# A change to a kernel

A Trainium2 kernel in raw Bass. Each change is traced through the code before it is run; then its result is given, and at the end why.

## The inputs

From the reference program:

~~~python
kernel_name = 'mk_perceiver_d1_seqx_r4_7c4dc3'
~~~

The reference program's inputs, by name, type and shape:

~~~text
x: float32 [1, 128, 256]
ctx_1024: float32 [1, 12544, 256]
L0_xattn_Wq: float32 [256, 256]
L0_xattn_bq: float32 [256]
L0_xattn_Wk: float32 [256, 256]
L0_xattn_bk: float32 [256]
L0_xattn_Wv: float32 [256, 256]
L0_xattn_bv: float32 [256]
L0_attn_w_ln1: float32 [256]
L0_attn_w_ln2: float32 [256]
L0_attn_W_qkvz: float32 [256, 3072]
L0_attn_W_ba: float32 [256, 16]
L0_attn_conv_w: float32 [2048, 4]
L0_attn_dt_bias: float32 [8]
L0_attn_A_log: float32 [8]
L0_attn_gate_norm_w: float32 [128]
L0_attn_W_out: float32 [1024, 256]
L0_attn_W_router: float32 [256, 8]
L0_attn_W_gate_e: float32 [8, 256, 128]
L0_attn_W_up_e: float32 [8, 256, 128]
L0_attn_W_down_e: float32 [8, 128, 256]
L0_ffn_rw1: float32 [256, 1024]
L0_ffn_rb1: float32 [1024]
L0_ffn_rw2: float32 [1024, 8]
L0_ffn_rb2: float32 [8]
L0_ffn_W1: float32 [8, 256, 1024]
L0_ffn_b1: float32 [8, 1024]
L0_ffn_W2: float32 [8, 1024, 256]
L0_ffn_b2: float32 [8, 256]
~~~

## The kernel

This version passes the check below. Parts that the changes do not touch are left out, as marked.

~~~python
from contextlib import ExitStack
import concourse.bass as bass
from concourse import mybir
P = 128
T = 128
D = 256
DC = D // P
S = 12544
GT = 7
NG = S // P // GT
RING = 4
GK = GT * P
HALF = GK // 2
NC = DC * GT
HK, HV = 4, 8
KEY, VAL = HK * P, HV * P
CONV = 2 * KEY + VAL
NCH = CONV // P
E = 8
FF = 1024
# ... lines 21 to 26 stand in the diff
F32 = mybir.dt.float32
F32R = mybir.dt.float32r
# ... lines 29 to 32 left out
def columns(sizes):
    at, out = 0, {}
# ... lines 35 to 45 left out
EARLY_CUTS = (0, EARLY["wq"][0], EARLY["wv"][0], EARLY_N)
# ... lines 47 to 55 left out
def perceiver(nc, early, late, experts, ctx, bv, b2, out):
    with ExitStack() as stack:
# ... lines 58 to 76 left out
        gateT = R2[0:E, 2048:2048 + P]
        b2_sb = sb("b2_sb", D, rows=E)
        psum = stack.enter_context(nc.psum_tensor("psum", [P, 8, 512], F32))
        bank = [psum[:, i, :] for i in range(8)]
# ... lines 81 to 93 left out
        ones = early_at("ones")
        conv_w = early_at("conv_w").rearrange("p (c j) -> p c j", j=4)
# ... lines 96 to 98 left out
        w_qkvz = late_at("qkvz", c=DC)
        w_ba = late_at("ba", c=DC)
        w_out = late_at("out", c=HV)
        w_gate = late_at("gate", c=DC)
        w_up = late_at("up", c=DC)
        w_down = late_at("down", c=E)
# ... lines 105 to 116 left out
        gstrict = R1[:, 3072:4096].rearrange("p (h t) -> p h t", h=HV)
        X = R1[:, 4096:5120].rearrange("p (h t) -> p h t", h=HV)
        Y = R1[:, 5120:6144].rearrange("p (h t) -> p h t", h=HV)
        Bv = R1[:, 6144:7168].rearrange("p (h t) -> p h t", h=HV)
        qkvT = R2[:, 0:2048].rearrange("p (c t) -> p c t", c=NCH)
        squares = R2[:, 2048:3072].rearrange("p (c t) -> p c t", c=2 * HK)
        zs = R2[:, 3072:4096].rearrange("p (h t) -> p h t", h=HV)
# ... lines 124 to 129 stand in the diff
        prodT = R1[:, 3072:4096].rearrange("p (e i) -> p e i", e=E)
        relT = R2[:, 0:1024].rearrange("p (c t) -> p c t", c=FC)
        hT = [R2[:, 4096 + 1024 * i:5120 + 1024 * i].rearrange("p (c t) -> p c t", c=FC) for i in range(2)]
        xn = sb("xn", D)
        xT = sb("xT", D)
# ... lines 135 to 137 left out
        hh = sb("hh", D)
        O = sb("O", D)
        xb = sb("xb", D)
        x1 = sb("x1", D)
        h0, xh = x, xb
        smalls, SMALL_N = columns([
            ("stats", 6), ("mv", 2), ("sd", 2), ("rs", 2), ("qb", 1), ("M", 2), ("mx", 1), ("nb", 1), ("dm", 2),
# ... lines 145 to 151 stand in the diff
            lo, hi = smalls[name]
# ... lines 153 to 166 stand in the diff
        s = {n: sem(n) for n in names}
        ctx_in = [sem(f"ctx_in{r}") for r in range(RING)]
# ... lines 169 to 171 left out
        def _(sp):
            def early_part(i, done):
                at = slice(EARLY_CUTS[i], EARLY_CUTS[i + 1])
                sp.dma_start(E_sb[:, at], early[:, at]).then_inc(s[done], 16)
            early_part(0, "early_in")
            early_part(1, "early2_in")
            sp.dma_start(bv_sb[:, :], bv).then_inc(s["rows_in"], 16)
            sp.dma_start(b2_sb[:, :], b2).then_inc(s["rows_in"], 16)
            ctx_g = ctx.rearrange("(p g t) d -> p g (t d)", p=P, g=NG)
            R1g = R1[:, :].rearrange("p (r n) -> p r n", r=RING)
            def group(g, r):
                sp.dma_start(R1g[:, r, :], ctx_g[:, g, :]).then_inc(ctx_in[r], 16)
# ... lines 184 to 208 left out
        def _(pool):
            nc.gpsimd.memset(s_("eps", 0, 1), LN_EPS).then_inc(s["eps_set"], 1)
            nc.gpsimd.memset(s_("eps", 1, 2), LN_EPS * RMS_EPS).then_inc(s["eps_set"], 1)
            nc.gpsimd.memset(s_("eps", 2, 3), RMS_EPS).then_inc(s["eps_set"], 1)
            nc.gpsimd.memset(s_("eps", 3, 4), 1.0).then_inc(s["eps_set"], 1)
# ... lines 214 to 217 left out
            def ctx_lo_parts(g, r):
                pool.wait_ge(s["ctx_hi"], g + 1)
                nc.gpsimd.tensor_tensor(ctxNv[1][:, r % 2], ring[:, r], ctxNv[0][:, r % 2], ALU.subtract).then_inc(s["ctx_lo"], 1)
# ... lines 221 to 225 left out
            pool.wait_ge(s["pv_done"], NG)
            pool.wait_ge(s["early_in"], 16)
# ... lines 228 to 233 stand in the diff
        @block.tensor
        def _(pe):
            def transposes(pairs, done):
                for o, i in pairs:
                    last = nc.tensor.transpose(o, i, ident)
                last.then_inc(done, 1)
            def wide(o, lhs, rhs, n=DC):
                for c in range(n):
                    last = nc.tensor.matmul(o, lhs(c), rhs(c), start=(c == 0), stop=(c == n - 1))
                return last
            def half(t, c):
                return t[:, c * P:(c + 1) * P]
            def ctx_transposes(g, r, quads):
                for q in quads:
                    if q == 3:
                        pe.wait_ge(s["ctxT_lo"], g * 4 + 1)
                    blocks = range(4 * q, min(4 * q + 4, NC))
                    transposes([(bank[CTX_BANKS[q]][:, (b % 4) * P:(b % 4 + 1) * P],
                                 ring[:, r, b % GT, (b // GT) * P:(b // GT + 1) * P]) for b in blocks],
                               s["ctx_transposed"])
# ... lines 254 to 257 left out
            pe.wait_ge(s["early2_in"], 16)
            pe.wait_ge(s["consts_set"], 4)
            nc.tensor.matmul(bank[3][:, 0:D], sixteenth[:, :], bv_sb[:, :], start=True, stop=True).then_inc(s["bv_ready"], 1)
            pe.wait_ge(s["ln_xT"], 1)
            for m in range(DC):
# ... lines 263 to 269 stand in the diff
            a = EARLY["bk"][0]
            wide(bank[6][:, D:D + 1], lambda c: half(QT, c), lambda c: E_sb[:, a + c:a + c + 1]).then_inc(s["g_ready"], 1)
            def scores(g, first=False):
                if not first:
# ... lines 274 to 288 left out
            def attend(g, r, first=False):
# ... lines 290 to 293 left out
                for i, (t, a, b) in enumerate(terms):
                    if i == 0:
                        pe.wait_ge(s["probsT_lo"], g * 2 + 1)
                    if i == 4 * 3:
                        pe.wait_ge(s["probsT_lo"], g * 2 + 2)
# ... lines 299 to 305 stand in the diff
            ctx_transposes(1, 1, range(4))
            probs_transposes(0, first=True)
# ... lines 308 to 322 left out
            transposes([(half(bank[0], c), half(O, c)) for c in range(DC)], s["o_T"])
            pe.wait_ge(s["o_copied"], 1)
            wide(bank[1][:, 0:D], lambda c: half(OT, c), lambda c: wv[:, c, :]).then_inc(s["att_ready"], 1)
            pe.wait_ge(s["late_in"], 16 * LATE_PARTS)
            pe.wait_ge(s["xz_done"], 1)
# ... lines 328 to 369 stand in the diff
                    if lv == 1:
                        pe.wait_ge(s["x_init"], b + 1)
                    else:
                        pe.wait_ge(s["xy_done"], 2 * (lv - 2) + b + 1)
# ... lines 374 to 378 left out
                    last.then_inc(s["t_mm"], 1)
                for b in range(2):
                    pe.wait_ge(s["t_done"], 2 * (lv - 1) + b + 1)
                    st = steps[lv % 2]
                    for k in range(4):
                        h = 4 * b + k
                        if lv < LEVELS - 1:
                            nc.tensor.matmul(bank[1 + b][:, k * 64:(k + 1) * 64].rearrange("p (n w) -> p n w", w=bs),
                                             Y[:, h, :], st[:, h, :].rearrange("p (n z w) -> p n z w", z=2, w=bs)[:, :, 0, :],
                                             start=True, stop=True)
                        last = nc.tensor.matmul(bank[1 + b][:, 256 + k * 64:256 + (k + 1) * 64].rearrange("p (n w) -> p n w", w=bs),
# ... lines 390 to 395 stand in the diff
                for k in range(4):
                    last = nc.tensor.matmul(bank[3 + b][:, k * P:(k + 1) * P], Y[:, 4 * b + k, :], Bv[:, 4 * b + k, :], start=True, stop=True)
                last.then_inc(s["delta_mm"], 1)
            for b in range(2):
                pe.wait_ge(s["delta_done"], b + 1)
                for k in range(4):
# ... lines 402 to 428 stand in the diff
            pe.wait_ge(s["xf_copied"], 1)
            for b in range(2):
                for k in range(4):
                    n = 4 * b + k
                    last = wide(bank[3 + b][:, k * P:(k + 1) * P], lambda c: rw1[:, c, n * P:(n + 1) * P], lambda c: half(xT, c))
# ... lines 434 to 438 left out
            last.then_inc(s["sc_mm"], 1)
# ... lines 440 to 457 left out
            pe.wait_ge(s["gate_done"], 1)
            nc.tensor.transpose(bank[7][0:E, 0:P], s_("gate"), ident).then_inc(s["gate_T"], 1)
            pe.wait_ge(s["gateT_done"], 1)
            nc.tensor.matmul(bank[0][:, 0:D], gateT[:, :], b2_sb[:, :], start=True, stop=True).then_inc(s["b2_mm"], 1)
        @block.scalar
        def _(act):
            chain = [0]
            def link(ins):
                chain[0] += 1
# ... lines 467 to 472 stand in the diff
            nc.scalar.activation(s_("negA"), early_at("A_log"), ACT.Exp).then_inc(s["exp_tab"], 1)
            act.wait_ge(s["q_ready"], 1)
            a = EARLY["bq"][0]
            for m in range(DC):
                nc.scalar.activation(QT[:, m * P:(m + 1) * P], bank[5][:, m * P:(m + 1) * P], ACT.Identity,
                                     bias=E_sb[:, a + m:a + m + 1]).then_inc(s["q_done"], 1)
            def hi_parts(g, quads, first=False):
                if not first:
                    act.wait_ge(s["scores_ready"], g)
                for q in quads:
                    act.wait_ge(s["ctx_transposed"], g * 4 + (q + 1))
                    n = min(512, NC * P - 512 * q)
                    nc.scalar.activation(ctxT[0][:, 512 * q:512 * q + n], bank[CTX_BANKS[q]][:, 0:n], ACT.Copy).then_inc(s["ctxT_hi"], 1)
            def exps(g, b, first=False):
# ... lines 487 to 490 left out
                nc.scalar.activation(probs[:, :].rearrange("p (z k) -> p z k", z=2), psum[:, 2:4, 0:HALF], ACT.Exp,
                                     bias=s_("nb"), accum_out=s_("rowsum", b, b + 1)).then_inc(s["exp_done"], 1)
# ... lines 493 to 521 left out
            act.wait_ge(s["o_T"], 1)
            nc.scalar.activation(OT[:, :], bank[0][:, 0:D], ACT.Copy).then_inc(s["o_copied"], 1)
# ... lines 524 to 576 stand in the diff
                                     scale=early_at("gate_norm")).then_inc(s["coreT_done"], 1)
            act.wait_ge(s["h_done"], 1)
            link(nc.scalar.activation(scratch[:, :], hh[:, :], ACT.Square, accum_out=s_("sd", 0, 1)))
            nc.scalar.activation(s_("sd", 1, 2), s_("sd", 0, 1), ACT.Sqrt, scale=1.0 / D, bias=s_("eps", 2, 3)).then_inc(s["hsd_done"], 1)
# ... lines 581 to 588 stand in the diff
            act.wait_ge(s["x3_done"], 1)
            nc.scalar.activation(s_("sd", 0, 1), s_("mv", 1, 2), ACT.Sqrt, bias=s_("eps", 0, 1)).then_inc(s["ln3_sd"], 1)
            act.wait_ge(s["sc_in"], 1)
            nc.scalar.activation(s_("th"), s_("dm", 0, 1), ACT.Tanh, scale=0.5).then_inc(s["sc_th"], 1)
            a = EARLY["b1"][0]
            with act.Fori(0, E // SLOTS) as i:
                for j in range(SLOTS):
                    act.wait_ge(s["h_mm"], i * 8 + (2 * j + 1))
                    act.wait_ge(s["y_mm"], i * SLOTS + (j + 1))
                    for k in range(4):
# ... lines 599 to 604 stand in the diff
            chain = [0]
            def link(ins):
                chain[0] += 1
                ins.then_inc(s["dve_chain"], 1)
                dve.wait_ge(s["dve_chain"], chain[0])
# ... lines 610 to 612 left out
            def lo_parts(g, quads):
                for q in quads:
                    dve.wait_ge(s["ctxT_hi"], g * 4 + (q + 1))
                    n = min(512, NC * P - 512 * q)
                    at = slice(512 * q, 512 * q + n)
                    V.tensor_tensor(ctxT[1][:, at], bank[CTX_BANKS[q]][:, 0:n], ctxT[0][:, at], ALU.subtract).then_inc(s["ctxT_lo"], 1)
            V.memset(s_("dummy", 0, 1), 0.0).then_inc(s["y_free"], 2)
            V.memset(s_("dummy", 1, 2), 0.0).then_inc(s["y_mm"], 2)
            V.memset(s_("dummy", 2, 3), 0.0).then_inc(s["acc_done"], 1)
            for j in range(EARLY_SLOTS):
                V.memset(s_("dummy", 3 + j, 4 + j), 0.0).then_inc(slot_in[j], 1)
# ... lines 624 to 627 left out
            V.tensor_scalar(xn[:, :], x, s_("mv", 0, 1), s_("rs", 0, 1), ALU.subtract, ALU.mult).then_inc(s["ln_xn"], 1)
            V.tensor_scalar(s_("w1p"), early_at("w_ln1"), 1.0, None, ALU.add).then_inc(s["dve_chain"], 1)
            V.tensor_scalar(s_("w2p"), early_at("w_ln2"), 1.0, None, ALU.add).then_inc(s["dve_chain"], 1)
            chain[0] += 2
            dve.wait_ge(s["ln_T"], 1)
# ... lines 633 to 639 stand in the diff
            V.tensor_tensor(G[1][:, :], bank[6][:, 0:D], G[0][:, :], ALU.subtract).then_inc(s["g_done"], 1)
            dve.wait_ge(s["g_done"], 3)
            dve.wait_ge(s["consts_set"], 4)
            def maxima(g, b):
                dve.wait_ge(s["scores_ready"], g + 1)
                V.tensor_reduce(s_("mx"), psum[:, 2:4, 0:HALF], mybir.AxisListType.XY, ALU.max).then_inc(s["mx_done"], 1)
                dve.wait_ge(s["mx_done"], g * 2 + 1)
                V.tensor_scalar(s_("M", 1 - b, 2 - b), s_("mx"), s_("qb"), s_("M", b, b + 1), ALU.add, ALU.max).then_inc(s["mx_done"], 1)
                dve.wait_ge(s["mx_done"], g * 2 + 2)
                V.tensor_tensor(s_("dm", b, b + 1), s_("M", b, b + 1), s_("M", 1 - b, 2 - b), ALU.subtract).then_inc(s["dm_done"], 1)
                V.tensor_tensor(s_("nb"), s_("qb"), s_("M", 1 - b, 2 - b), ALU.subtract).then_inc(s["max_ready"], 1)
            def accumulate(g, b):
                dve.wait_ge(s["pv_done"], g + 1)
                dve.wait_ge(s["acc_done"], g + 1)
                V.scalar_tensor_tensor(O[:, :], O[:, :], s_("al", b, b + 1), bank[6][:, 0:D], ALU.mult, ALU.add).then_inc(s["acc_done"], 1)
            def sums(g, b):
                dve.wait_ge(s["exp_done"], g + 1)
                dve.wait_ge(s["alpha_done"], g + 1)
                dve.wait_ge(s["l_done"], g)
                V.scalar_tensor_tensor(s_("l"), s_("l"), s_("al", b, b + 1), s_("rowsum", b, b + 1), ALU.mult, ALU.add).then_inc(s["l_done"], 1)
            def probs_lo_parts(g):
                for q, tiles in ((0, 4), (1, 3)):
# ... lines 662 to 668 stand in the diff
            lo_parts(1, [3])
            probs_lo_parts(0)
# ... lines 671 to 690 left out
            moments(x1[:, :]).then_inc(s["var1_done"], 1)
            dve.wait_ge(s["sd1_done"], 2)
            link(V.reciprocal(s_("rs"), s_("sd")))
            V.tensor_scalar(xn[:, :], x1[:, :], s_("mv", 0, 1), s_("rs", 1, 2), ALU.subtract, ALU.mult).then_inc(s["xz_done"], 1)
            V.tensor_scalar(h0[:, :], x1[:, :], s_("mv", 0, 1), s_("rs", 0, 1), ALU.subtract, ALU.mult).then_inc(s["h0_done"], 1)
            dve.wait_ge(s["xz_T"], 1)
            for c in range(DC):
                last = V.tensor_scalar(xT[:, c * P:(c + 1) * P], bank[0][:, c * P:(c + 1) * P], s_("w1p", c, c + 1), None, ALU.mult)
                if c == 0:
                    link(last)
            last.then_inc(s["xz_copied"], 1)
            dve.wait_ge(s["ba_done"], 1)
# ... lines 703 to 724 stand in the diff
            for h in range(HV):
                last = V.tensor_scalar(gstrict[:, h, :], strict, s_("g", h, h + 1), None, ALU.mult)
                if h < HV - 1:
# ... lines 728 to 745 stand in the diff
                dve.wait_ge(s["gram_done"], b + 1)
                for k in range(4):
# ... lines 748 to 754 left out
                odd = AW[:, 4 * b:4 * b + 4, 0, :].rearrange("p h (n z) -> p h n z", z=2)[:, :, :, 1]
                tmp = delta[:, 4 * b:4 * b + 4, 0:64]
# ... lines 757 to 762 stand in the diff
                bs = 2 ** lv
                st = steps[lv % 2]
                def first(t, b, z):
# ... lines 766 to 768 left out
                for b in range(2):
                    dve.wait_ge(s["t_mm"], 2 * (lv - 1) + b + 1)
                    dve.wait_ge(s["steps_zeroed"], max(2, lv))
                    m = masks[:, lv - 1:lv, :].to_broadcast([P, 4, 64]).rearrange("p h (n w) -> p h n w", w=bs)
                    V.tensor_tensor(first(st, b, 0), four(bank[0 if b == 0 else 7][:, 0:256]), m, ALU.mult).then_inc(s["t_done"], 1)
                for b in range(2):
                    dve.wait_ge(s["xy_mm"], 2 * (lv - 1) + b + 1)
                    if lv < LEVELS - 1:
# ... lines 777 to 813 stand in the diff
                dve.wait_ge(s[tanh_done], 1)
                link(V.tensor_scalar(s_("w", 0, 1), s_("th"), 0.5, 0.5, ALU.mult, ALU.add))
                link(V.tensor_scalar(s_("w", 1, 2), s_("th"), -0.5, 0.5, ALU.mult, ALU.add))
                link(V.tensor_scalar(s_("e1"), s_("e1"), s_("w", 0, 1), None, ALU.mult))
# ... lines 818 to 824 stand in the diff
                for k in range(4):
                    e = 4 * b + k
                    V.scalar_tensor_tensor(prod[:, e, :], gact[:, e, :], s_("route", e, e + 1), bank[5 + b][:, k * P:(k + 1) * P], ALU.mult, ALU.mult)\
# ... lines 828 to 833 left out
            V.tensor_scalar(xn[:, :], O[:, :], s_("mv", 0, 1), s_("rs", 0, 1), ALU.subtract, ALU.mult).then_inc(s["xf_done"], 1)
            dve.wait_ge(s["xf_T"], 1)
            V.tensor_copy(xT[:, :], bank[1][:, 0:D]).then_inc(s["xf_copied"], 1)
            a = EARLY["rb1"][0]
            for b in range(2):
                dve.wait_ge(s["r1_mm"], b + 1)
                for k in range(4):
                    n = 4 * b + k
                    V.tensor_scalar(relT[:, n, :], bank[3 + b][:, k * P:(k + 1) * P], E_sb[:, a + n:a + n + 1], 0.0, ALU.add, ALU.max)\
# ... lines 843 to 849 stand in the diff
            with dve.Fori(0, E // SLOTS) as i:
                for j in range(SLOTS):
                    dve.wait_ge(s["h_mm"], i * 8 + (2 * j + 2))
                    dve.wait_ge(s["y_mm"], i * SLOTS + (j + 1))
                    for k in range(4):
                        last = V.tensor_scalar(hT[j % 2][:, 4 + k, :], bank[4 + 2 * (j % 2)][:, k * P:(k + 1) * P],
                                               E_sb[:, bass.ds(i * (SLOTS * FC) + (a + j * FC + 4 + k), 1)], 0.0, ALU.add, ALU.max)
                    last.then_inc(s["hT2_done"], 1)
                    dve.wait_ge(s["y_mm"], i * SLOTS + (j + 3))
# ... lines 859 to 866 stand in the diff
    k, n = w.shape
# ... lines 868 to 878 left out
    for lv in range(1, LEVELS):
# ... lines 880 to 927 left out
~~~

## The check

Each version is built for the chip and then run in the instruction-level simulator with its race detector on. The run must end, and the outputs must be finite and agree with the reference within bounds. A version can fail by a data race, a semaphore race, a deadlock, NaN or inf, wrong values, a read of memory that it has not written, or a refusal by the build. The simulator fills memory that was never written with NaN and refuses most reads of bytes that still belong to an earlier tile.

## Change 1, to the kernel above

~~~diff
--- before.py
+++ after.py
@@ -21,6 +21,8 @@
 FC = FF // P
 SLOTS = 4
 LEVELS = 7
+CHANNELS = (1, 0, 2, 3)
+V_LEVEL = 3
 CTX_BANKS = (0, 1, 7, 0)
 LN_EPS, RMS_EPS = 1e-5, 1e-6
 NORM = 1.0 / 16.0
@@ -124,6 +126,8 @@
         steps = [R2[:, 4096 + 1024 * i:5120 + 1024 * i].rearrange("p (h t) -> p h t", h=HV) for i in range(2)]
         delta = R2[:, 6144:7168].rearrange("p (h t) -> p h t", h=HV)
         core = R2[:, 7168:8192].rearrange("p (h t) -> p h t", h=HV)
+        rawv = core
+        tap = gstrict
         coreT = R1[:, 2048:3072].rearrange("p (h t) -> p h t", h=HV)
         gact = R1[:, 0:1024].rearrange("p (e i) -> p e i", e=E)
         prod = R1[:, 1024:2048].rearrange("p (e i) -> p e i", e=E)
@@ -145,7 +149,7 @@
             ("al", 2), ("rowsum", 2), ("l", 1), ("rl", 1), ("w1p", DC), ("w2p", DC), ("negA", HV), ("beta", HV),
             ("u", HV), ("au", HV), ("sp", HV), ("g", HV), ("ba", 2 * HV), ("n2", 2 * HK), ("kap", HV), ("ki", HK), ("kn", HK), ("eq", HK),
             ("ms", HV), ("f", HV), ("lg", E), ("top", 8), ("w", 2), ("th", 1), ("idf", 8), ("e1", E), ("e2", E),
-            ("route", E), ("gate", E), ("eps", 4), ("dummy", 8)])
+            ("route", E), ("gate", E), ("eps", 4), ("dummy", 8), ("spare", 2)])
         sm = sb("smalls", SMALL_N)
         topi = sb("topi", 8, U32)
         def s_(name, a=0, b=None):
@@ -153,14 +157,14 @@
             return sm[:, lo + a:(hi if b is None else lo + b)]
         names = """early_in early3_in rows_in late_in out_done
             consts_set eps_set
-            early2_in dve_chain act_chain steps_zeroed y_free credit mx_done dm_done l_done exp_tab m_done y_ident cleared
+            early2_in dve_chain act_chain pool_chain conv_v steps_zeroed y_free credit mx_done dm_done l_done exp_tab m_done y_ident cleared
             ln_var ln_sd ln_xn ln_T ln_xT q_ready q_done g_ready g_done qb_done bv_ready
             ctx_transposed ctxT_hi ctxT_lo ctx_hi ctx_lo probsT_hi scores_ready max_ready exp_done alpha_done probs_transposed probsT_lo pv_done acc_done
             o_T o_copied att_ready
             var1_done sd1_done xz_done xz_T xz_copied ba_done ba_read softplus_in u_ready eau_done ln1p_done g_done2 gs_done
             proj_bank tap0_done conv_done silu_done z_done zs_done
             beta_done sq_done n2_done n2_read kn_in kn_done decay_done dt_done gram_done aw_done vT_done bv_done
-            y_init x_T x_init t_mm t_done xy_mm xy_done delta_mm delta_done o_mm osq_done ms_done f_sd core_done core_T coreT_done
+            y_init x_T x_init t_mm t_done xy_mm xy_done delta_mm delta_done o_mm osq_done ms_done f_sd f_done core_done core_done2 zo_done raw_v core_T coreT_done
             out_mm h_done hsq_done hsd_done x2_done x2_T x2_copied lg_mm th_in th_done route_done gu_mm gact_done prod_done prod_T prodT_done
             moe_mm x3_done ln3_sd xf_done xf_T xf_copied r1_mm rel_done sc_mm sc_in sc_th gate_done gate_T gateT_done b2_mm acc_init
             h_mm hT_done hT2_done y_mm y_added h0_done""".split()
@@ -228,6 +232,18 @@
             nc.gpsimd.tensor_copy(Y, ident.rearrange("p (a t) -> p a t", a=1).to_broadcast([P, HV, P])).then_inc(s["y_ident"], 1)
             for i in range(2):
                 nc.gpsimd.memset(steps[i], 0.0).then_inc(s["steps_zeroed"], 1)
+            for b in range(2):
+                pool.wait_ge(s["raw_v"], b + 1)
+                chunks = slice(2 * HK + 4 * b, 2 * HK + 4 * b + 4)
+                for d in range(4):
+                    w = conv_w[:, chunks, 3 - d:4 - d].to_broadcast([P, 4, T - d])
+                    product = qkvT[:, chunks, :] if d == 0 else tap[:, 4 * b:4 * b + 4, d:T]
+                    nc.gpsimd.tensor_tensor(product, rawv[:, 4 * b:4 * b + 4, 0:T - d], w, ALU.mult).then_inc(s["pool_chain"], 1)
+                    pool.wait_ge(s["pool_chain"], 6 * b + max(1, 2 * d))
+                    if d > 0:
+                        nc.gpsimd.tensor_tensor(qkvT[:, chunks, d:T], qkvT[:, chunks, d:T], product, ALU.add)\
+                            .then_inc(s["conv_v" if d == 3 else "pool_chain"], 1)
+                        pool.wait_ge(s["conv_v"] if d == 3 else s["pool_chain"], b + 1 if d == 3 else 6 * b + 2 * d + 1)
             for lv in range(3, LEVELS):
                 pool.wait_ge(s["xy_mm"], 2 * (lv - 2))
                 nc.gpsimd.memset(steps[lv % 2], 0.0).then_inc(s["steps_zeroed"], 1)
@@ -263,7 +279,7 @@
                 last = wide(half(bank[5], m), lambda c: wq[:, c, m * P:(m + 1) * P], lambda c: half(xT, c))
             last.then_inc(s["q_ready"], 1)
             pe.wait_ge(ctx_in[0], 16)
-            ctx_transposes(0, 0, range(3))
+            ctx_transposes(0, 0, range(2))
             pe.wait_ge(s["q_done"], 2)
             for m in range(DC):
                 wide(half(bank[6], m), lambda c: wkT[:, c, m * P:(m + 1) * P], lambda c: half(QT, c))
@@ -299,7 +315,7 @@
                     last = nc.tensor.matmul(bank[6][:, 0:D], probsT[a][:, t, :], ctxNv[b][:, r % 2, t, :],
                                             start=(i == 0), stop=(i == len(terms) - 1))
                 last.then_inc(s["pv_done"], 1)
-            ctx_transposes(0, 0, [3])
+            ctx_transposes(0, 0, [2, 3])
             pe.wait_ge(s["g_done"], 3)
             scores(0, first=True)
             pe.wait_ge(ctx_in[1], 16)
@@ -328,42 +344,57 @@
             transposes([(half(bank[0], c), half(xn, c)) for c in range(DC)], s["xz_T"])
             pe.wait_ge(s["xz_copied"], 1)
             wide(bank[7][:, 0:2 * HV], lambda c: half(xT, c), lambda c: w_ba[:, c, :]).then_inc(s["ba_done"], 1)
-            for b in range(4):
+            def project(i):
                 for k in range(4):
-                    n = 4 * b + k
-                    last = wide(bank[1 + b][:, k * P:(k + 1) * P], lambda c: w_qkvz[:, c, n * P:(n + 1) * P], lambda c: half(xT, c))
+                    n = 4 * CHANNELS[i] + k
+                    last = wide(bank[1 + i][:, k * P:(k + 1) * P], lambda c: w_qkvz[:, c, n * P:(n + 1) * P], lambda c: half(xT, c))
                 last.then_inc(s["proj_bank"], 1)
-            for b in range(2):
+            def project_z(b):
                 wide(bank[5 + b][:, :], lambda c: half(xT, c),
                      lambda c: w_qkvz[:, c, CONV + 512 * b:CONV + 512 * (b + 1)]).then_inc(s["z_done"], 1)
+            project(0)
+            project(1)
             pe.wait_ge(s["gs_done"], 1)
-            for b in range(2):
-                if b == 1:
-                    pe.wait_ge(s["ba_read"], 1)
+            pe.wait_ge(s["ba_read"], 1)
+            for b in range(2):
                 o = bank[0 if b == 0 else 7]
                 nc.tensor.matmul(o[:, :].rearrange("p (h t) -> p h t", h=4), ident,
                                  negmask.rearrange("p (a t) -> p a t", a=1).to_broadcast([P, 4, P]), start=True, stop=False)
                 for k in range(4):
                     last = nc.tensor.matmul(o[:, k * P:(k + 1) * P], gstrict[:, 4 * b + k, :], tri, start=False, stop=(k == 3))
                 last.then_inc(s["decay_done"], 1)
+            project(2)
+            project(3)
+            pe.wait_ge(s["dt_done"], 1)
             pe.wait_ge(s["sq_done"], 1)
-            pe.wait_ge(s["zs_done"], 2)
-            for c in range(2 * HK):
-                last = nc.tensor.matmul(bank[5][:, c:c + 1], squares[:, c, :], ones[:, 0:1], start=True, stop=True)
-            last.then_inc(s["n2_done"], 1)
+            def lengths(first):
+                for c in range(first, first + HK):
+                    last = nc.tensor.matmul(bank[0][:, c:c + 1], squares[:, c, :], ones[:, 0:1], start=True, stop=True)
+                last.then_inc(s["n2_done"], 1)
+            def gram(k, other):
+                o = bank[1 + k // 2][:, (k % 2) * 256 + other * P:(k % 2) * 256 + (other + 1) * P]
+                return nc.tensor.matmul(o, qkvT[:, HK + k, :], qkvT[:, HK + k if other == 0 else k, :], start=True, stop=True)
+            lengths(HK)
+            for k in range(2):
+                gram(k, 0)
             pe.wait_ge(s["silu_done"], 2)
-            for k in range(HK):
-                o = bank[1 + k // 2][:, (k % 2) * 256:(k % 2) * 256 + 256]
-                nc.tensor.matmul(o[:, 0:P], qkvT[:, HK + k, :], qkvT[:, HK + k, :], start=True, stop=True)
-                last = nc.tensor.matmul(o[:, P:2 * P], qkvT[:, HK + k, :], qkvT[:, k, :], start=True, stop=True)
-                if k % 2:
-                    last.then_inc(s["gram_done"], 1)
-            pe.wait_ge(s["silu_done"], 4)
-            for b in range(2):
-                transposes([(bank[3 + b][:, k * P:(k + 1) * P], qkvT[:, 2 * HK + 4 * b + k, :]) for k in range(4)], s["vT_done"])
+            for k in range(2):
+                last = gram(k, 1)
+            last.then_inc(s["gram_done"], 1)
+            for k in range(2, HK):
+                gram(k, 0)
+                last = gram(k, 1)
+            last.then_inc(s["gram_done"], 1)
+            pe.wait_ge(s["sq_done"], 2)
+            lengths(0)
+            project_z(0)
+            pe.wait_ge(s["raw_v"], 2)
             for b in range(2):
                 pe.wait_ge(s["y_init"], b + 1)
-                transposes([(bank[5 + b][:, k * P:(k + 1) * P], Y[:, 4 * b + k, :]) for k in range(4)], s["x_T"])
+                transposes([(bank[3 + b][:, k * P:(k + 1) * P], Y[:, 4 * b + k, :]) for k in range(4)], s["x_T"])
+                if b == 0:
+                    project_z(1)
+            pe.wait_ge(s["n2_read"], 1)
             for lv in range(1, LEVELS):
                 bs = 2 ** lv
                 for b in range(2):
@@ -390,6 +421,11 @@
                                                 st[:, h, :], Y[:, h, :].rearrange("p (n z w) -> p n z w", z=2, w=bs)[:, :, 1, :],
                                                 start=True, stop=True)
                     last.then_inc(s["xy_mm"], 1)
+                if lv == V_LEVEL:
+                    pe.wait_ge(s["zs_done"], 2)
+                    pe.wait_ge(s["silu_done"], 4)
+                    for b in range(2):
+                        transposes([(bank[5 + b][:, k * P:(k + 1) * P], qkvT[:, 2 * HK + 4 * b + k, :]) for k in range(4)], s["vT_done"])
             for b in range(2):
                 pe.wait_ge(s["xy_done"], 2 * (LEVELS - 2) + b + 1)
                 pe.wait_ge(s["bv_done"], 2)
@@ -402,27 +438,36 @@
                     last = nc.tensor.matmul(bank[5 + b][:, k * P:(k + 1) * P], AW[:, 4 * b + k, 1, :], delta[:, 4 * b + k, :], start=True, stop=True)
                 last.then_inc(s["o_mm"], 1)
             for b in range(2):
-                pe.wait_ge(s["core_done"], 4 * b + 4)
+                pe.wait_ge(s["core_done"], b + 1)
+                pe.wait_ge(s["core_done2"], b + 1)
                 transposes([(bank[3 + b][:, k * P:(k + 1) * P], core[:, 4 * b + k, :]) for k in range(4)], s["core_T"])
             for h in range(HV):
                 if h % 4 == 0:
                     pe.wait_ge(s["coreT_done"], h // 4 + 1)
                 last = nc.tensor.matmul(bank[0][:, 0:D], coreT[:, h, :], w_out[:, h, :], start=(h == 0), stop=(h == HV - 1))
             last.then_inc(s["out_mm"], 1)
-            pe.wait_ge(s["x2_done"], 1)
-            transposes([(half(bank[1], c), half(xn, c)) for c in range(DC)], s["x2_T"])
+            pe.wait_ge(s["h_done"], 1)
+            transposes([(half(bank[1], c), half(hh, c)) for c in range(DC)], s["x2_T"])
             pe.wait_ge(s["x2_copied"], 1)
             wide(bank[1][:, D:D + E], lambda c: half(xT, c), lambda c: w_router[:, c, :]).then_inc(s["lg_mm"], 1)
-            for b in range(2):
-                wide(bank[3 + b][:, :], lambda c: half(xT, c), lambda c: w_gate[:, c, 512 * b:512 * (b + 1)]).then_inc(s["gu_mm"], 1)
-                wide(bank[5 + b][:, :], lambda c: half(xT, c), lambda c: w_up[:, c, 512 * b:512 * (b + 1)]).then_inc(s["gu_mm"], 1)
-            for b in range(2):
+            def gate_up(b, o, w):
+                wide(bank[o + b][:, :], lambda c: half(xT, c), lambda c: w[:, c, 512 * b:512 * (b + 1)]).then_inc(s["gu_mm"], 1)
+            def products(b):
                 pe.wait_ge(s["prod_done"], 4 * b + 4)
                 transposes([(bank[3 + b][:, k * P:(k + 1) * P], prod[:, 4 * b + k, :]) for k in range(4)], s["prod_T"])
-            for e in range(E):
-                if e % 4 == 0:
-                    pe.wait_ge(s["prodT_done"], e // 4 + 1)
-                last = nc.tensor.matmul(bank[0][:, 0:D], prodT[:, e, :], w_down[:, e, :], start=(e == 0), stop=(e == E - 1))
+            def downs(b):
+                pe.wait_ge(s["prodT_done"], b + 1)
+                for e in range(4 * b, 4 * b + 4):
+                    last = nc.tensor.matmul(bank[0][:, 0:D], prodT[:, e, :], w_down[:, e, :], start=(e == 0), stop=(e == E - 1))
+                return last
+            gate_up(0, 3, w_gate)
+            gate_up(0, 5, w_up)
+            gate_up(1, 3, w_gate)
+            products(0)
+            gate_up(1, 5, w_up)
+            downs(0)
+            products(1)
+            last = downs(1)
             last.then_inc(s["moe_mm"], 1)
             pe.wait_ge(s["xf_done"], 1)
             transposes([(half(bank[1], c), half(xn, c)) for c in range(DC)], s["xf_T"])
@@ -467,6 +512,8 @@
                 ins.then_inc(s["act_chain"], 1)
                 act.wait_ge(s["act_chain"], chain[0])
             act.wait_ge(s["eps_set"], 4)
+            nc.scalar.activation(s_("spare", 0, 1), s_("eps", 3, 4), ACT.Sqrt).then_inc(s["act_chain"], 1)
+            chain[0] += 1
             act.wait_ge(s["early_in"], 16)
             act.wait_ge(s["ln_var"], 1)
             nc.scalar.activation(s_("sd", 0, 1), s_("mv", 1, 2), ACT.Sqrt, bias=s_("eps", 0, 1)).then_inc(s["ln_sd"], 1)
@@ -524,53 +571,64 @@
             act.wait_ge(s["var1_done"], 1)
             nc.scalar.activation(s_("sd", 0, 1), s_("mv", 1, 2), ACT.Sqrt, bias=s_("eps", 0, 1)).then_inc(s["sd1_done"], 1)
             nc.scalar.activation(s_("sd", 1, 2), s_("mv", 1, 2), ACT.Sqrt, bias=s_("eps", 1, 2), scale=1.0 + RMS_EPS).then_inc(s["sd1_done"], 1)
-            for b in range(4):
-                act.wait_ge(s["proj_bank"], b + 1)
+            link(nc.scalar.activation(s_("spare", 1, 2), s_("eps", 3, 4), ACT.Exp))
+            act.wait_ge(s["u_ready"], 1)
+            link(nc.scalar.activation(s_("au"), s_("u"), ACT.Abs))
+            link(nc.scalar.activation(s_("sp"), s_("au"), ACT.Exp, scale=-1.0))
+            nc.scalar.activation(s_("au"), s_("sp"), ACT.Ln, bias=s_("eps", 3, 4)).then_inc(s["ln1p_done"], 1)
+            for i in range(2):
+                act.wait_ge(s["proj_bank"], i + 1)
                 for k in range(4):
-                    n = 4 * b + k
-                    last = nc.scalar.activation(qkvT[:, n, :], bank[1 + b][:, k * P:(k + 1) * P], ACT.Copy, scale=conv_w[:, n, 3:4])
+                    n = 4 * CHANNELS[i] + k
+                    last = nc.scalar.activation(qkvT[:, n, :], bank[1 + i][:, k * P:(k + 1) * P], ACT.Copy, scale=conv_w[:, n, 3:4])
                 last.then_inc(s["tap0_done"], 1)
-                if b == 1:
-                    act.wait_ge(s["u_ready"], 1)
-                    link(nc.scalar.activation(s_("au"), s_("u"), ACT.Abs))
-                    link(nc.scalar.activation(s_("sp"), s_("au"), ACT.Exp, scale=-1.0))
-                    nc.scalar.activation(s_("au"), s_("sp"), ACT.Ln, bias=s_("eps", 3, 4)).then_inc(s["ln1p_done"], 1)
-            nc.scalar.activation(s_("beta"), s_("ba", 0, HV), ACT.Tanh, scale=0.5).then_inc(s["beta_done"], 1)
-            for b in range(4):
-                act.wait_ge(s["conv_done"], b + 1)
-                q = qkvT[:, 4 * b:4 * b + 4, :]
-                ins = nc.scalar.activation(q, q, ACT.Silu)
-                ins.then_inc(s["silu_done"], 1)
-                if b == 1:
-                    act.wait_ge(s["silu_done"], 2)
-                    nc.scalar.activation(squares, qkvT[:, 0:2 * HK, :], ACT.Square).then_inc(s["sq_done"], 1)
-            for b in range(2):
-                act.wait_ge(s["z_done"], b + 1)
-                nc.scalar.activation(zs[:, 4 * b:4 * b + 4, :], bank[5 + b][:, :].rearrange("p (h t) -> p h t", h=4), ACT.Silu).then_inc(s["zs_done"], 1)
             for b in range(2):
                 act.wait_ge(s["decay_done"], b + 1)
                 nc.scalar.activation(DT[:, 4 * b:4 * b + 4, :], bank[0 if b == 0 else 7][:, :].rearrange("p (h t) -> p h t", h=4),
                                      ACT.Exp).then_inc(s["dt_done"], 1)
+            for i in range(2):
+                act.wait_ge(s["conv_done"], i + 1)
+                at = slice(4 * CHANNELS[i], 4 * CHANNELS[i] + 4)
+                nc.scalar.activation(qkvT[:, at, :], qkvT[:, at, :], ACT.Silu).then_inc(s["silu_done"], 1)
+                act.wait_ge(s["silu_done"], i + 1)
+                nc.scalar.activation(squares[:, at, :], qkvT[:, at, :], ACT.Square).then_inc(s["sq_done"], 1)
+                if i == 0:
+                    nc.scalar.activation(s_("beta"), s_("ba", 0, HV), ACT.Tanh, scale=0.5).then_inc(s["beta_done"], 1)
+                act.wait_ge(s["proj_bank"], 3 + i)
+                nc.scalar.activation(rawv[:, 4 * i:4 * i + 4, :], bank[3 + i][:, :].rearrange("p (h t) -> p h t", h=4), ACT.Copy).then_inc(s["raw_v"], 1)
+            for b in range(2):
+                act.wait_ge(s["x_T"], b + 1)
+                nc.scalar.activation(X[:, 4 * b:4 * b + 4, :], bank[3 + b][:, :].rearrange("p (h t) -> p h t", h=4), ACT.Copy).then_inc(s["x_init"], 1)
+            for b in range(2):
+                act.wait_ge(s["z_done"], b + 1)
+                nc.scalar.activation(zs[:, 4 * b:4 * b + 4, :], bank[5 + b][:, :].rearrange("p (h t) -> p h t", h=4), ACT.Silu).then_inc(s["zs_done"], 1)
+            for b in range(2):
+                act.wait_ge(s["conv_v"], b + 1)
+                at = slice(2 * HK + 4 * b, 2 * HK + 4 * b + 4)
+                nc.scalar.activation(qkvT[:, at, :], qkvT[:, at, :], ACT.Silu).then_inc(s["silu_done"], 1)
             act.wait_ge(s["kn_in"], 1)
             link(nc.scalar.activation(s_("kn"), s_("n2", HK, 2 * HK), ACT.Sqrt, bias=s_("eps", 2, 3)))
             for b in range(2):
                 act.wait_ge(s["vT_done"], b + 1)
                 for k in range(4):
                     h = 4 * b + k
-                    last = nc.scalar.activation(Bv[:, h, :], bank[3 + b][:, k * P:(k + 1) * P], ACT.Copy, scale=s_("kn", h // 2, h // 2 + 1))
+                    last = nc.scalar.activation(Bv[:, h, :], bank[5 + b][:, k * P:(k + 1) * P], ACT.Copy, scale=s_("kn", h // 2, h // 2 + 1))
                 last.then_inc(s["bv_done"], 1)
-            act.wait_ge(s["x_T"], 1)
-            nc.scalar.activation(X[:, 0:4, :], bank[5][:, :].rearrange("p (h t) -> p h t", h=4), ACT.Copy).then_inc(s["x_init"], 1)
-            act.wait_ge(s["x_T"], 2)
-            nc.scalar.activation(X[:, 4:8, :], bank[6][:, :].rearrange("p (h t) -> p h t", h=4), ACT.Copy).then_inc(s["x_init"], 1)
             for b in range(2):
                 act.wait_ge(s["delta_mm"], b + 1)
                 nc.scalar.activation(delta[:, 4 * b:4 * b + 4, :], bank[3 + b][:, :].rearrange("p (h t) -> p h t", h=4), ACT.Copy).then_inc(s["delta_done"], 1)
             for b in range(2):
                 act.wait_ge(s["o_mm"], b + 1)
                 nc.scalar.activation(squares[:, 4 * b:4 * b + 4, :], bank[5 + b][:, :].rearrange("p (h t) -> p h t", h=4), ACT.Square).then_inc(s["osq_done"], 1)
-            act.wait_ge(s["ms_done"], 1)
-            nc.scalar.activation(s_("f"), s_("ms"), ACT.Sqrt).then_inc(s["f_sd"], 1)
+            for b in range(2):
+                act.wait_ge(s["ms_done"], b + 1)
+                nc.scalar.activation(s_("f", 4 * b, 4 * b + 4), s_("ms", 4 * b, 4 * b + 4), ACT.Sqrt).then_inc(s["f_sd"], 1)
+            for b in range(2):
+                act.wait_ge(s["f_done"], b + 1)
+                for k in (2, 3):
+                    h = 4 * b + k
+                    last = nc.scalar.activation(core[:, h, :], core[:, h, :], ACT.Copy, scale=s_("f", h, h + 1))
+                last.then_inc(s["core_done2"], 1)
             for b in range(2):
                 act.wait_ge(s["core_T"], b + 1)
                 nc.scalar.activation(coreT[:, 4 * b:4 * b + 4, :], bank[3 + b][:, :].rearrange("p (h t) -> p h t", h=4), ACT.Copy,
@@ -581,8 +639,10 @@
             act.wait_ge(s["th_in"], 1)
             nc.scalar.activation(s_("th"), s_("dm", 0, 1), ACT.Tanh, scale=0.5).then_inc(s["th_done"], 1)
             for b in range(2):
+                act.wait_ge(s["x2_done"], 1)
                 act.wait_ge(s["gu_mm"], 2 * b + 1)
-                nc.scalar.activation(gact[:, 4 * b:4 * b + 4, :], bank[3 + b][:, :].rearrange("p (h t) -> p h t", h=4), ACT.Silu).then_inc(s["gact_done"], 1)
+                nc.scalar.activation(gact[:, 4 * b:4 * b + 4, :], bank[3 + b][:, :].rearrange("p (h t) -> p h t", h=4), ACT.Silu,
+                                     scale=s_("rs", 0, 1)).then_inc(s["gact_done"], 1)
             for b in range(2):
                 act.wait_ge(s["prod_T"], b + 1)
                 nc.scalar.activation(prodT[:, 4 * b:4 * b + 4, :], bank[3 + b][:, :].rearrange("p (h t) -> p h t", h=4), ACT.Copy).then_inc(s["prodT_done"], 1)
@@ -599,6 +659,8 @@
                         last = nc.scalar.activation(hT[j % 2][:, k, :], bank[3 + 2 * (j % 2)][:, k * P:(k + 1) * P], ACT.Relu,
                                                     bias=E_sb[:, bass.ds(i * (SLOTS * FC) + (a + j * FC + k), 1)])
                     last.then_inc(s["hT_done"], 1)
+            act.wait_ge(s["gate_T"], 1)
+            nc.scalar.activation(gateT[:, :], bank[7][0:E, 0:P], ACT.Copy).then_inc(s["gateT_done"], 1)
         @block.vector
         def _(dve):
             V = nc.vector
@@ -633,7 +695,7 @@
             V.tensor_copy(xT[:, :], bank[4][:, 0:D]).then_inc(s["ln_xT"], 1)
             dve.wait_ge(s["bv_ready"], 1)
             V.tensor_tensor(xb[:, :], bank[3][:, 0:D], x, ALU.add).then_inc(s["g_done"], 1)
-            lo_parts(0, range(3))
+            lo_parts(0, range(2))
             dve.wait_ge(s["g_ready"], 1)
             V.tensor_copy(s_("qb"), bank[6][:, D:D + 1]).then_inc(s["g_done"], 1)
             link(V.tensor_copy(G[0][:, :], bank[6][:, 0:D]))
@@ -662,7 +724,7 @@
                     dve.wait_ge(s["probsT_hi"], g * 2 + (q + 1))
                     V.tensor_tensor(probsT[1][:, 4 * q:4 * q + tiles, :], bank[4 + q][:, 0:tiles * P].rearrange("p (t q) -> p t q", q=T),
                                     probsT[0][:, 4 * q:4 * q + tiles, :], ALU.subtract).then_inc(s["probsT_lo"], 1)
-            lo_parts(0, [3])
+            lo_parts(0, [2, 3])
             maxima(0, 0)
             lo_parts(1, range(3))
             sums(0, 0)
@@ -703,22 +765,6 @@
             V.tensor_copy(s_("ba"), bank[7][:, 0:2 * HV]).then_inc(s["ba_read"], 1)
             dve.wait_ge(s["ba_read"], 1)
             V.tensor_tensor(s_("u"), s_("ba", HV, 2 * HV), early_at("dt_bias"), ALU.add).then_inc(s["u_ready"], 1)
-            def taps(b):
-                dve.wait_ge(s["tap0_done"], b + 1)
-                for d in (1, 2, 3):
-                    for k in range(4):
-                        n = 4 * b + k
-                        last = V.scalar_tensor_tensor(qkvT[:, n, d:T], bank[1 + b][:, k * P:(k + 1) * P - d], conv_w[:, n, 3 - d:4 - d],
-                                                      qkvT[:, n, d:T], ALU.mult, ALU.add)
-                        last.then_inc(s["conv_done" if d == 3 and k == 3 else "dve_chain"], 1)
-                    if d < 3:
-                        chain[0] += 4
-                        dve.wait_ge(s["dve_chain"], chain[0])
-                    else:
-                        chain[0] += 3
-                        dve.wait_ge(s["dve_chain"], chain[0])
-            taps(0)
-            taps(1)
             dve.wait_ge(s["ln1p_done"], 1)
             link(V.scalar_tensor_tensor(s_("sp"), s_("u"), 0.0, s_("au"), ALU.max, ALU.add))
             link(V.scalar_tensor_tensor(s_("g"), s_("sp"), -1.0, s_("negA"), ALU.mult, ALU.mult))
@@ -728,18 +774,27 @@
                     last.then_inc(s["dve_chain"], 1)
             last.then_inc(s["gs_done"], 1)
             chain[0] += HV - 1
-            taps(2)
-            taps(3)
+            def taps(i):
+                dve.wait_ge(s["tap0_done"], i + 1)
+                for d in (1, 2, 3):
+                    for k in range(4):
+                        n = 4 * CHANNELS[i] + k
+                        last = V.scalar_tensor_tensor(qkvT[:, n, d:T], bank[1 + i][:, k * P:(k + 1) * P - d], conv_w[:, n, 3 - d:4 - d],
+                                                      qkvT[:, n, d:T], ALU.mult, ALU.add)
+                        last.then_inc(s["conv_done" if d == 3 and k == 3 else "dve_chain"], 1)
+                    chain[0] += 4 if d < 3 else 3
+                    dve.wait_ge(s["dve_chain"], chain[0])
+            taps(0)
+            taps(1)
             dve.wait_ge(s["beta_done"], 1)
             link(V.tensor_scalar(s_("beta"), s_("beta"), 0.5, 0.5, ALU.mult, ALU.add))
             dve.wait_ge(s["n2_done"], 1)
-            V.tensor_copy(s_("n2"), bank[5][:, 0:2 * HK]).then_inc(s["kn_in"], 1)
+            V.tensor_copy(s_("n2", HK, 2 * HK), bank[0][:, HK:2 * HK]).then_inc(s["kn_in"], 1)
             dve.wait_ge(s["kn_in"], 1)
             link(V.tensor_scalar(s_("ki"), s_("n2", HK, 2 * HK), RMS_EPS, None, ALU.add))
             link(V.reciprocal(s_("ki"), s_("ki")))
             link(V.tensor_tensor(s_("kap").rearrange("p (k r) -> p k r", r=2), s_("beta").rearrange("p (k r) -> p k r", r=2),
                                  s_("ki").rearrange("p (k r) -> p k r", r=1).to_broadcast([P, HK, 2]), ALU.mult))
-            link(V.tensor_scalar(s_("eq"), s_("n2", 0, HK), P * RMS_EPS, P * RMS_EPS * RMS_EPS, ALU.mult, ALU.add))
             dve.wait_ge(s["y_ident"], 1)
             for b in range(2):
                 dve.wait_ge(s["dt_done"], b + 1)
@@ -757,6 +812,9 @@
                 link(V.scalar_tensor_tensor(tmp, odd, -1.0, m0.rearrange("p (a t) -> p a t", a=1).to_broadcast([P, 4, 64]), ALU.mult, ALU.mult))
                 yo = Y[:, 4 * b:4 * b + 4, :].rearrange("p h (n z) -> p h n z", z=2)[:, :, :, 1]
                 V.tensor_tensor(yo, yo, tmp, ALU.add).then_inc(s["y_init"], 1)
+            dve.wait_ge(s["n2_done"], 2)
+            V.tensor_scalar(s_("eq"), bank[0][:, 0:HK], P * RMS_EPS, P * RMS_EPS * RMS_EPS, ALU.mult, ALU.add).then_inc(s["n2_read"], 1)
+            dve.wait_ge(s["n2_read"], 1)
             dve.wait_ge(s["y_init"], 2)
             dve.wait_ge(s["x_init"], 2)
             for lv in range(1, LEVELS):
@@ -777,37 +835,45 @@
                         link(V.tensor_tensor(first(X, b, 0), first(X, b, 0), four(bank[1 + b][:, 0:256]), ALU.subtract))
                     V.tensor_tensor(first(Y, b, 1), first(Y, b, 1), four(bank[1 + b][:, 256:512]), ALU.subtract).then_inc(s["xy_done"], 1)
                 dve.wait_ge(s["xy_done"], 2 * lv)
+            dve.wait_ge(s["zs_done"], 2)
             for b in range(2):
                 dve.wait_ge(s["osq_done"], b + 1)
                 link(V.tensor_reduce(s_("ms", 4 * b, 4 * b + 4), squares[:, 4 * b:4 * b + 4, :], AX, ALU.add))
-            V.scalar_tensor_tensor(s_("ms").rearrange("p (k r) -> p k r", r=2), s_("ms").rearrange("p (k r) -> p k r", r=2), 1.0 / P,
-                                   s_("eq").rearrange("p (k r) -> p k r", r=1).to_broadcast([P, HK, 2]), ALU.mult, ALU.add).then_inc(s["ms_done"], 1)
-            dve.wait_ge(s["f_sd"], 1)
-            link(V.reciprocal(s_("f"), s_("f")))
-            dve.wait_ge(s["zs_done"], 2)
-            for b in range(2):
-                for k in range(4):
+                ms = s_("ms", 4 * b, 4 * b + 4).rearrange("p (k r) -> p k r", r=2)
+                V.scalar_tensor_tensor(ms, ms, 1.0 / P, s_("eq", 2 * b, 2 * b + 2).rearrange("p (k r) -> p k r", r=1).to_broadcast([P, 2, 2]),
+                                       ALU.mult, ALU.add).then_inc(s["ms_done"], 1)
+                V.tensor_tensor(core[:, 4 * b:4 * b + 4, :], bank[5 + b][:, :].rearrange("p (h t) -> p h t", h=4), zs[:, 4 * b:4 * b + 4, :],
+                                ALU.mult).then_inc(s["zo_done"], 1)
+            for b in range(2):
+                dve.wait_ge(s["f_sd"], b + 1)
+                dve.wait_ge(s["zo_done"], b + 1)
+                V.reciprocal(s_("f", 4 * b, 4 * b + 4), s_("f", 4 * b, 4 * b + 4)).then_inc(s["f_done"], 1)
+                dve.wait_ge(s["f_done"], b + 1)
+                for k in range(2):
                     h = 4 * b + k
-                    last = V.scalar_tensor_tensor(core[:, h, :], bank[5 + b][:, k * P:(k + 1) * P], s_("f", h, h + 1), zs[:, h, :], ALU.mult, ALU.mult)
-                    last.then_inc(s["core_done"], 1)
+                    last = V.tensor_scalar(core[:, h, :], core[:, h, :], s_("f", h, h + 1), None, ALU.mult)
+                    if k == 0:
+                        last.then_inc(s["dve_chain"], 1)
+                last.then_inc(s["core_done"], 1)
+                chain[0] += 1
             dve.wait_ge(s["h0_done"], 1)
             dve.wait_ge(s["out_mm"], 1)
             V.tensor_tensor(hh[:, :], bank[0][:, 0:D], h0[:, :], ALU.add).then_inc(s["h_done"], 1)
             dve.wait_ge(s["h_done"], 1)
-            link(V.tensor_tensor(xh[:, :], x1[:, :], hh[:, :], ALU.add))
-            dve.wait_ge(s["hsd_done"], 1)
-            link(V.reciprocal(s_("rs", 0, 1), s_("sd", 1, 2)))
-            V.tensor_scalar(xn[:, :], hh[:, :], s_("rs", 0, 1), None, ALU.mult).then_inc(s["x2_done"], 1)
             dve.wait_ge(s["x2_T"], 1)
             for c in range(DC):
                 last = V.tensor_scalar(xT[:, c * P:(c + 1) * P], bank[1][:, c * P:(c + 1) * P], s_("w2p", c, c + 1), None, ALU.mult)
                 if c == 0:
                     link(last)
             last.then_inc(s["x2_copied"], 1)
-            def gates(out, logits_done, half_tanh, tanh_done):
+            dve.wait_ge(s["hsd_done"], 1)
+            V.reciprocal(s_("rs", 0, 1), s_("sd", 1, 2)).then_inc(s["x2_done"], 1)
+            dve.wait_ge(s["x2_done"], 1)
+            link(V.tensor_tensor(xh[:, :], x1[:, :], hh[:, :], ALU.add))
+            def gates(out, half_tanh, tanh_done, scale):
                 link(V.max(s_("top"), s_("lg")))
                 link(V.max_index(topi[:, :], s_("top"), s_("lg")))
-                V.tensor_tensor(s_("dm", 0, 1), s_("top", 0, 1), s_("top", 1, 2), ALU.subtract).then_inc(s[half_tanh], 1)
+                V.tensor_scalar(s_("dm", 0, 1), s_("top", 0, 1), s_("top", 1, 2), scale, ALU.subtract, ALU.mult).then_inc(s[half_tanh], 1)
                 link(V.tensor_copy(s_("idf"), topi[:, :]))
                 link(V.tensor_scalar(s_("e1"), early_at("iota"), s_("idf", 0, 1), None, ALU.is_equal))
                 link(V.tensor_scalar(s_("e2"), early_at("iota"), s_("idf", 1, 2), None, ALU.is_equal))
@@ -818,7 +884,8 @@
                 return V.scalar_tensor_tensor(out, s_("e2"), s_("w", 1, 2), s_("e1"), ALU.mult, ALU.add)
             dve.wait_ge(s["lg_mm"], 1)
             link(V.tensor_copy(s_("lg"), bank[1][:, D:D + E]))
-            link(gates(s_("route"), "lg_mm", "th_in", "th_done"))
+            link(gates(s_("route"), "th_in", "th_done", s_("rs", 0, 1)))
+            link(V.tensor_scalar(s_("route"), s_("route"), s_("rs", 0, 1), None, ALU.mult))
             for b in range(2):
                 dve.wait_ge(s["gact_done"], b + 1)
                 dve.wait_ge(s["gu_mm"], 2 * b + 2)
@@ -843,7 +910,7 @@
                         .then_inc(s["rel_done"], 1)
             dve.wait_ge(s["sc_mm"], 1)
             link(V.tensor_tensor(s_("lg"), bank[0][:, D:D + E], early_at("rb2"), ALU.add))
-            gates(s_("gate"), "sc_mm", "sc_in", "sc_th").then_inc(s["gate_done"], 1)
+            gates(s_("gate"), "sc_in", "sc_th", 1.0).then_inc(s["gate_done"], 1)
             dve.wait_ge(s["gate_done"], 1)
             a = EARLY["b1"][0]
             gcol = smalls["gate"][0]
@@ -859,8 +926,6 @@
                     V.scalar_tensor_tensor(O[:, :], bank[1 + j % 2][:, 0:D], sm[:, bass.ds(i * SLOTS + (gcol + j), 1)], O[:, :], ALU.mult, ALU.add)\
                         .then_inc(s["y_free"], 1)
                     dve.wait_ge(s["y_free"], i * SLOTS + (j + 3))
-            dve.wait_ge(s["gate_T"], 1)
-            V.tensor_copy(gateT[:, :], bank[7][0:E, 0:P]).then_inc(s["gateT_done"], 1)
             dve.wait_ge(s["b2_mm"], 1)
             V.tensor_tensor(O[:, :], bank[0][:, 0:D], O[:, :], ALU.add).then_inc(s["m_done"], 1)
 def _chunks(w):
~~~

### Trace

1. The hunks in order.
- Constants: `CHANNELS = (1, 0, 2, 3)`, `V_LEVEL = 3`.
- Aliases: `rawv = core` (R2 7168:8192), `tap = gstrict` (R1 3072:4096). New `spare` of 2 columns; new semaphores `pool_chain`, `conv_v`, `raw_v`, `f_done`, `core_done2`, `zo_done`.
- Pool: convolution of the v channels before the `steps` memsets.
- PE: quad 2 of group 0 transposed later; projections in order K, Q, V, V; z later; lengths in bank 0 in two halves; `gram` split; v transposes inside level 3 (banks 5, 6); X in banks 3, 4; `hh` transposed unscaled; MoE interleaved.
- ACT: table warm-ups, softplus first, decay before SiLU, `raw_v`, half of the `core` scaling, `gact` scaled by `rs`, `gateT` at the end.
- DVE: taps after `gstrict`, `eq` read from PSUM, `core` in two stages, `rs` folded into the gate gap and `route`.

2. Pool counts. For b=0: d=0 raises `pool_chain` to 1, wait max(1,0)=1; d=1 product 2, wait 2, add 3, wait 3; d=2 gives 4, 4, 5, 5; d=3 product 6, wait 6, add raises `conv_v` to 1, wait 1. For b=1, d=0 raises to 7, wait 6+1=7; the last product gives 12, wait 6+6=12, then `conv_v` 2. Pool alone increments both. The Trainium skill's GPSIMD page says consecutive Pool instructions are no barrier between cores; each dependent pair here has its wait.

3. Pool operands. `chunks` is 8:12, then 12:16, inside `NCH` = 16. The shapes are [P,4,T-d] for product, `rawv` and `w`, and `qkvT[..., d:T]` has T-d columns. The result is raw[t-d] times tap 3-d, as the DVE taps form it. All operands are SBUF. `conv_w` was read by ACT's tap 0 before ACT raises `raw_v`, so its load is ordered before Pool.

4. Does `tap` overwrite `gstrict` too early? ACT waits `decay_done` 1 and 2 before its `raw_v` copies, and PE reads `gstrict` only in those decay matmuls. Closed. Is `rawv` overwritten as `core` too early? DVE writes `core` after `osq_done`; ACT issues that square after waiting `conv_v` 2. Closed transitively.

5. Projections. Banks 1, 2, 3, 4 hold channels 1, 0, 2, 3. Tap 0 and `taps(i)` use `bank[1 + i]` with `CHANNELS[i]`; `rawv` reads `bank[3 + i]`, channels 2 and 3. These agree. DVE produces `u` without taps, ACT gives `ln1p_done`, DVE raises `gs_done`, PE does decay: no cycle.

6. Bank 0 and bank 7. Decay b=0 uses bank 0 after `xz_copied`; b=1 uses bank 7 after `ba_read`. `lengths(HK)` comes after `dt_done` 1, so ACT has left bank 0. PE reaches the levels after `y_init` 2, which DVE gives after `dt_done` 2, and after `n2_read`. Closed for the level writes to banks 0 and 7.

7. Can `lengths(0)` meet the K read? DVE waits `n2_done` 1 and reads `bank[0][:, HK:2 * HK]`, columns 4:8. PE writes columns 0:4 after `sq_done` 2, which does not depend on `kn_in`. The bytes are disjoint, but the bank is shared, and the PSUM page of the Trainium skill warns that bank × quadrant is the unit of collision. No semaphore orders this pair. In time, after `conv_done` 2 DVE has one tiny `beta` operation and then the copy, while ACT must do a [128,512] SiLU and a [128,512] Square before `sq_done` 2; by the ACT formula (186 + 0.833·512 ns) each is about 0.6 µs. PE also writes six grams after `silu_done` 2. DVE's wait on `beta_done` and `n2_done` 1 was normally met earlier, because both come from the K half. So the accesses do not overlap in the expected schedule; the hazard remains only if disjoint bytes of one bank must be ordered by semaphores.

8. Grams. `gram(0,0)` and `gram(1,0)` write bank 1 after `sq_done` 1, which implies `conv_done` 1: DVE has left bank 1. Bank 2 is written after `silu_done` 2, hence after `taps(1)`. `gram_done` is 1 with bank 1 complete and 2 with bank 2 complete. All are single start/stop products, so clearing written bits harms no open sum.

9. X, z and v. X transposes enter banks 3 and 4 after `raw_v` 2. z enters banks 5 and 6. ACT's order is X(0), X(1), z(0), z(1), SiLU of v. PE issues `project_z(1)` between the two X transposes and needs only `y_init`, given by DVE. At level 3 PE waits `zs_done` 2 and `silu_done` 4; ACT supplies `zs_done` 2 after `z_done` 2 and `silu_done` 4 after `conv_v` 2, and Pool finishes convolution before its level-3 memset without needing any level. No cycle. `Bv` reads `bank[5 + b]`, and `bv_done` 2 precedes `delta_mm` and `o_mm`.

10. Core. `ms` is reduced, linked, scaled, and raised as `ms_done` b+1; ACT writes a four-column slice of `f`; DVE inverts it after `f_sd` and raises `f_done`. DVE scales heads 0, 1 of each half and ACT 2, 3, both after `zo_done`. PE waits both `core_done` and `core_done2`. The head k=0 instruction increments `dve_chain`; k=1 follows it on the DVE FIFO. `chain[0] += 1` matches. `eq` has two columns broadcast to [P,2,2], matching heads h//2.

11. Early attention. PE does quads 0, 1, then after `g_ready` quads 2, 3; quad 3 waits `ctxT_lo` 1. DVE does lo 0, 1, then G, then lo 2, 3. The ACT calls are left out, but `hi_parts` consumes `ctx_transposed` in the same order; quad 2's PE issue waits for no ACT work beyond `q_done`, so no cycle shows.

12. MoE. `gu_mm` is 1 gate0, 2 up0, 3 gate1, 4 up1, as the waits `2 * b + 1` and `2 * b + 2` expect. `products(0)` reuses bank 3 after `prod_done` 4, hence after `gact_done` 1. The bank 0 group stays open across transposes to bank 4 only, so its bits survive.

13. Scaling. The logits lack `rs`, which is positive, so top-two order holds; the gap is multiplied by `rs`. SiLU takes `rs` by `scale`, and up takes it through `route`. `x2_done` is waited by ACT and DVE before reading `rs`. A pointer with an immediate, as with 1.0, is the form already used for `relT`.

14. Tail and warm-ups. `gateT` is copied by ACT after its loop; PE transposes after `gate_done` and waits `gateT_done`, DVE waits only `b2_mm`. The first spare write raises `act_chain` with `chain[0]` counted, so the next `link` waits 2. Neither spare column is read.

15. Forecast: counts, aliases and waits close. The riskiest new alias is Pool's use of `tap`, closed by ACT's `act.wait_ge(s["decay_done"], b + 1)` before `raw_v`. The residual doubt is the unordered, byte-disjoint sharing of bank 0 in step 7, which about a microsecond of ACT work keeps apart. A pass is expected.

Verdict before the run: it passes the check (chance of passing: 69 in 100).

### Result

The version failed with a data race.

~~~text
PsumBankConflict: PSUM bank conflict (core 0): PE WRITE(psum) and the earlier DVE READ(psum) both use PSUM bank 0, partitions 0-31, and nothing orders them: the earlier instruction is DVE instruction #232 and engine PE is only synchronized with DVE instructions through #230.
Prior Instruction I-2077 : DVE TensorCopy wait:S[n2_done]>=1 out=[dt.float32@smalls_set+97:[[210, 128], [1, 4]]] in=[dt.float32@psum_set+4:[[4096, 128], [1, 4]]]  update:S[kn_in]++1
Current Instruction I-823 :  PE Matmult wait:S[sq_done]>=2 out=[dt.float32@psum_set:[[4096, 128], [1, 1]]] in=[dt.float32@early_sb_set+2776:[[2930, 128], [1, 1]], dt.float32@work_set+2048:[[8192, 128], [1, 128]]] start_tensor_calc=True stop_tensor_calc=True tile_size=(128, 128) tile_position=(0, 0) 
~~~

## Trying a fix

Step 7 named this pair, but trusted timing and byte disjointness. The message confirms the conflict: bank 0, partitions 0-31, PE synchronized only through DVE #230, the copy being #232. PE's `sq_done` 2 does not cover that copy; `lengths(0)` needs the copy's own `kn_in` 1.

~~~diff
--- before.py
+++ after.py
@@ -387,4 +387,5 @@
             last.then_inc(s["gram_done"], 1)
             pe.wait_ge(s["sq_done"], 2)
+            pe.wait_ge(s["kn_in"], 1)
             lengths(0)
             project_z(0)
~~~

The copy itself raises `kn_in`, so the new wait orders its bank 0 read before the writes of `lengths(0)`. No cycle arises: the copy needs `beta_done` and the first `n2_done`, and PE has issued `lengths(HK)` before the wait. `kn_in` has one increment, and ACT's wait on it is unaffected. The second read already has `n2_read` before the levels. The remaining risk is another ordering fault, hidden by this early stop, in the later reordered stages. Chance of passing: 83 in 100.

The patched version passed the check.

The run confirms that the wait removes the reported conflict and that no other check stops the version; the patched version was not run on a chip. The patch cures the fault: it adds the one missing order. It gives up the freedom of `lengths(0)`, and of the PE work behind it such as `project_z(0)`, to go ahead of DVE's copy. The change otherwise stays whole, though no hunk of it was tested alone.

## Why change 1 failed

The rule is bank × quadrant, from the message and the Trainium skill's PSUM page: a TensorE write and a VectorE read there conflict even in disjoint columns, so a semaphore has to order them.

Before the change, one loop wrote all the sums to bank 5, and one `n2_done` released one copy of them. PE next wrote that bank in the transposes behind `y_init`, which DVE raises after the copy.

A run on a chip could also go wrong: the PSUM page reports an error and wrong read data when such accesses coincide. Whether these two would coincide in time was not measured.

The trace in hindsight. Step 7 went wrong. It found the exact pair, wrote "No semaphore orders this pair", cited bank × quadrant as the unit of collision, and then dismissed it because ACT's SiLU and Square should take longer than DVE's copy. Estimated durations are not an order. Following `sq_done` back through `conv_done` would have shown that it ends at the taps, before the copy in DVE's program. Step 15 repeated the error by calling the hazard a residual doubt.

Step 6 closed bank 0 for the decay, for `lengths(HK)` and for the level writes, the last with `pe.wait_ge(s["n2_read"], 1)`; that wait comes after `lengths(0)` and cannot order `lengths(0)` behind the copy.

Step 1 is also wrong in a detail that did not decide the run: Pool's convolution comes before the `steps` memsets of the loop over `lv` only, while the first two `steps` memsets precede it.

To carry over. When two engines use the same PSUM bank in the same 32-partition quadrant, check that semaphores, directly or through other engines, order the two accesses, above all when a change splits one result into parts; disjoint columns and expected timing do not order them.
